# Start-up of the one-hot table lookups in the DLRM tower: table-load semaphores, and the order of table splits, lookups and first kernel-chunk splits on ScalarE and VectorE

A Trainium2 kernel in raw Bass, reviewed for correctness before it was run.

## The reference

~~~python
import numpy as np
import jax
import jax.numpy as jnp
def _softmax(x, axis=-1):
    return jax.nn.softmax(x, axis=axis)
def _gelu(x):
    return jax.nn.gelu(x, approximate=True)
def _silu(x):
    return jax.nn.silu(x)
def _sigmoid(x):
    return jax.nn.sigmoid(x)
def _layernorm(x, axis=-1, eps=1e-05):
    m = jnp.mean(x, axis=axis, keepdims=True)
    v = jnp.var(x, axis=axis, keepdims=True)
    return (x - m) / jnp.sqrt(v + eps)
def _scatter_add(tgt, idx, src, axis=0):
    return tgt.at[idx].add(src)
def _segment_sum(src, seg, n):
    return jax.ops.segment_sum(src, seg, n)
kernel_name = 'mk_dlrm_tower_d1_rec_r8_a5b8d8'
def setup_inputs(seed: int=0):
    np.random.seed(seed)
    _w = jnp.asarray
    def _rec_inputs():
        import jax
        import jax.numpy as jnp
        _tk = jax.random.key(seed)
        dense_ctx = jax.random.normal(jax.random.fold_in(_tk, 190), (512, 16), jnp.float32)
        ids = jnp.stack([jax.random.randint(jax.random.fold_in(_tk, 200 + f), (512,), 0, v, jnp.int32) for f, v in enumerate([1250, 1250, 1250, 1000, 12500, 12500, 1000, 1250, 125000, 1000, 1000, 1250, 1250, 1000, 12500, 12500, 1000, 12500, 1000, 125000, 12500, 1000, 1000, 12500, 1000, 12500, 12500, 1000, 1250, 12500, 1000, 12500])], axis=1)
        tbl_0 = 0.05 * jax.random.normal(jax.random.fold_in(_tk, 500 + 0), (1250, 64), jnp.float32)
        tbl_1 = 0.05 * jax.random.normal(jax.random.fold_in(_tk, 500 + 1), (1250, 64), jnp.float32)
        tbl_2 = 0.05 * jax.random.normal(jax.random.fold_in(_tk, 500 + 2), (1250, 64), jnp.float32)
        tbl_3 = 0.05 * jax.random.normal(jax.random.fold_in(_tk, 500 + 3), (1000, 64), jnp.float32)
        tbl_4 = 0.05 * jax.random.normal(jax.random.fold_in(_tk, 500 + 4), (12500, 64), jnp.float32)
        tbl_5 = 0.05 * jax.random.normal(jax.random.fold_in(_tk, 500 + 5), (12500, 64), jnp.float32)
        tbl_6 = 0.05 * jax.random.normal(jax.random.fold_in(_tk, 500 + 6), (1000, 64), jnp.float32)
        tbl_7 = 0.05 * jax.random.normal(jax.random.fold_in(_tk, 500 + 7), (1250, 64), jnp.float32)
        tbl_8 = 0.05 * jax.random.normal(jax.random.fold_in(_tk, 500 + 8), (125000, 64), jnp.float32)
        tbl_9 = 0.05 * jax.random.normal(jax.random.fold_in(_tk, 500 + 9), (1000, 64), jnp.float32)
        tbl_10 = 0.05 * jax.random.normal(jax.random.fold_in(_tk, 500 + 10), (1000, 64), jnp.float32)
        tbl_11 = 0.05 * jax.random.normal(jax.random.fold_in(_tk, 500 + 11), (1250, 64), jnp.float32)
        tbl_12 = 0.05 * jax.random.normal(jax.random.fold_in(_tk, 500 + 12), (1250, 64), jnp.float32)
        tbl_13 = 0.05 * jax.random.normal(jax.random.fold_in(_tk, 500 + 13), (1000, 64), jnp.float32)
        tbl_14 = 0.05 * jax.random.normal(jax.random.fold_in(_tk, 500 + 14), (12500, 64), jnp.float32)
        tbl_15 = 0.05 * jax.random.normal(jax.random.fold_in(_tk, 500 + 15), (12500, 64), jnp.float32)
        tbl_16 = 0.05 * jax.random.normal(jax.random.fold_in(_tk, 500 + 16), (1000, 64), jnp.float32)
        tbl_17 = 0.05 * jax.random.normal(jax.random.fold_in(_tk, 500 + 17), (12500, 64), jnp.float32)
        tbl_18 = 0.05 * jax.random.normal(jax.random.fold_in(_tk, 500 + 18), (1000, 64), jnp.float32)
        tbl_19 = 0.05 * jax.random.normal(jax.random.fold_in(_tk, 500 + 19), (125000, 64), jnp.float32)
        tbl_20 = 0.05 * jax.random.normal(jax.random.fold_in(_tk, 500 + 20), (12500, 64), jnp.float32)
        tbl_21 = 0.05 * jax.random.normal(jax.random.fold_in(_tk, 500 + 21), (1000, 64), jnp.float32)
        tbl_22 = 0.05 * jax.random.normal(jax.random.fold_in(_tk, 500 + 22), (1000, 64), jnp.float32)
        tbl_23 = 0.05 * jax.random.normal(jax.random.fold_in(_tk, 500 + 23), (12500, 64), jnp.float32)
        tbl_24 = 0.05 * jax.random.normal(jax.random.fold_in(_tk, 500 + 24), (1000, 64), jnp.float32)
        tbl_25 = 0.05 * jax.random.normal(jax.random.fold_in(_tk, 500 + 25), (12500, 64), jnp.float32)
        tbl_26 = 0.05 * jax.random.normal(jax.random.fold_in(_tk, 500 + 26), (12500, 64), jnp.float32)
        tbl_27 = 0.05 * jax.random.normal(jax.random.fold_in(_tk, 500 + 27), (1000, 64), jnp.float32)
        tbl_28 = 0.05 * jax.random.normal(jax.random.fold_in(_tk, 500 + 28), (1250, 64), jnp.float32)
        tbl_29 = 0.05 * jax.random.normal(jax.random.fold_in(_tk, 500 + 29), (12500, 64), jnp.float32)
        tbl_30 = 0.05 * jax.random.normal(jax.random.fold_in(_tk, 500 + 30), (1000, 64), jnp.float32)
        tbl_31 = 0.05 * jax.random.normal(jax.random.fold_in(_tk, 500 + 31), (12500, 64), jnp.float32)
        _rk = jax.random.fold_in(_tk, 7)
        W_top1 = 0.0441942 * jax.random.normal(jax.random.fold_in(_tk, 801), (512, 512), jnp.float32)
        W_top2 = 0.0441942 * jax.random.normal(jax.random.fold_in(_tk, 802), (512, 256), jnp.float32)
        W_top3 = 0.0625 * jax.random.normal(jax.random.fold_in(_tk, 803), (256, 1), jnp.float32)
        b_top1 = jnp.zeros((512,), jnp.float32)
        b_top2 = jnp.zeros((256,), jnp.float32)
        return (dense_ctx, ids, tbl_0, tbl_1, tbl_2, tbl_3, tbl_4, tbl_5, tbl_6, tbl_7, tbl_8, tbl_9, tbl_10, tbl_11, tbl_12, tbl_13, tbl_14, tbl_15, tbl_16, tbl_17, tbl_18, tbl_19, tbl_20, tbl_21, tbl_22, tbl_23, tbl_24, tbl_25, tbl_26, tbl_27, tbl_28, tbl_29, tbl_30, tbl_31, W_top1, b_top1, W_top2, b_top2, W_top3)
    dense_ctx, ids, tbl_0, tbl_1, tbl_2, tbl_3, tbl_4, tbl_5, tbl_6, tbl_7, tbl_8, tbl_9, tbl_10, tbl_11, tbl_12, tbl_13, tbl_14, tbl_15, tbl_16, tbl_17, tbl_18, tbl_19, tbl_20, tbl_21, tbl_22, tbl_23, tbl_24, tbl_25, tbl_26, tbl_27, tbl_28, tbl_29, tbl_30, tbl_31, W_top1, b_top1, W_top2, b_top2, W_top3 = _rec_inputs()
    def _L0_rec_setup():
        import jax, jax.numpy as jnp
        import numpy as np
        B = 256
        NUM_FIELDS = 32
        EMBED = 64
        P = NUM_FIELDS * (NUM_FIELDS - 1) // 2
        _ROW, _COL = np.triu_indices(NUM_FIELDS, k=1)
        ROW_IDX = jnp.asarray(_ROW, dtype=jnp.int32)
        COL_IDX = jnp.asarray(_COL, dtype=jnp.int32)
        key = jax.random.key(seed)
        k1, k2 = jax.random.split(key)
        emb_inputs = jax.random.normal(k1, (B, NUM_FIELDS, EMBED), dtype=jnp.float32)
        fan_in = P * EMBED
        fan_out = EMBED
        std = float(np.sqrt(2.0 / (fan_in + fan_out)))
        kernel = jax.random.normal(k2, (EMBED, P, EMBED), dtype=jnp.float32) * std
        return {'emb_inputs': emb_inputs, 'kernel': kernel}
    _L0_rec_all = _L0_rec_setup()
    _L0_rec_in = {k: v for k, v in _L0_rec_all.items() if k in ('kernel',)}
    del _L0_rec_all
    return {'dense_ctx': dense_ctx, 'ids': ids, 'tbl_0': tbl_0, 'tbl_1': tbl_1, 'tbl_2': tbl_2, 'tbl_3': tbl_3, 'tbl_4': tbl_4, 'tbl_5': tbl_5, 'tbl_6': tbl_6, 'tbl_7': tbl_7, 'tbl_8': tbl_8, 'tbl_9': tbl_9, 'tbl_10': tbl_10, 'tbl_11': tbl_11, 'tbl_12': tbl_12, 'tbl_13': tbl_13, 'tbl_14': tbl_14, 'tbl_15': tbl_15, 'tbl_16': tbl_16, 'tbl_17': tbl_17, 'tbl_18': tbl_18, 'tbl_19': tbl_19, 'tbl_20': tbl_20, 'tbl_21': tbl_21, 'tbl_22': tbl_22, 'tbl_23': tbl_23, 'tbl_24': tbl_24, 'tbl_25': tbl_25, 'tbl_26': tbl_26, 'tbl_27': tbl_27, 'tbl_28': tbl_28, 'tbl_29': tbl_29, 'tbl_30': tbl_30, 'tbl_31': tbl_31, 'W_top1': W_top1, 'b_top1': b_top1, 'W_top2': W_top2, 'b_top2': b_top2, 'W_top3': W_top3, 'L0_rec_kernel': _L0_rec_in['kernel']}
def reference(dense_ctx, ids, tbl_0, tbl_1, tbl_2, tbl_3, tbl_4, tbl_5, tbl_6, tbl_7, tbl_8, tbl_9, tbl_10, tbl_11, tbl_12, tbl_13, tbl_14, tbl_15, tbl_16, tbl_17, tbl_18, tbl_19, tbl_20, tbl_21, tbl_22, tbl_23, tbl_24, tbl_25, tbl_26, tbl_27, tbl_28, tbl_29, tbl_30, tbl_31, W_top1, b_top1, W_top2, b_top2, W_top3, L0_rec_kernel):
    import jax
    import jax.numpy as jnp
    def _L0_rec_ref(emb_inputs, kernel):
        import jax, jax.numpy as jnp
        import numpy as np
        B = 256
        NUM_FIELDS = 32
        EMBED = 64
        P = NUM_FIELDS * (NUM_FIELDS - 1) // 2
        _ROW, _COL = np.triu_indices(NUM_FIELDS, k=1)
        ROW_IDX = jnp.asarray(_ROW, dtype=jnp.int32)
        COL_IDX = jnp.asarray(_COL, dtype=jnp.int32)
        p = emb_inputs[:, ROW_IDX]
        q = emb_inputs[:, COL_IDX]
        return jnp.einsum('bne,hne,bnh->bn', p, kernel, q)
    e = jnp.stack([tbl_0[ids[:, 0]], tbl_1[ids[:, 1]], tbl_2[ids[:, 2]], tbl_3[ids[:, 3]], tbl_4[ids[:, 4]], tbl_5[ids[:, 5]], tbl_6[ids[:, 6]], tbl_7[ids[:, 7]], tbl_8[ids[:, 8]], tbl_9[ids[:, 9]], tbl_10[ids[:, 10]], tbl_11[ids[:, 11]], tbl_12[ids[:, 12]], tbl_13[ids[:, 13]], tbl_14[ids[:, 14]], tbl_15[ids[:, 15]], tbl_16[ids[:, 16]], tbl_17[ids[:, 17]], tbl_18[ids[:, 18]], tbl_19[ids[:, 19]], tbl_20[ids[:, 20]], tbl_21[ids[:, 21]], tbl_22[ids[:, 22]], tbl_23[ids[:, 23]], tbl_24[ids[:, 24]], tbl_25[ids[:, 25]], tbl_26[ids[:, 26]], tbl_27[ids[:, 27]], tbl_28[ids[:, 28]], tbl_29[ids[:, 29]], tbl_30[ids[:, 30]], tbl_31[ids[:, 31]]], axis=1)
    z = _L0_rec_ref(e, L0_rec_kernel)
    z = z.reshape(z.shape[0], -1)
    h = jnp.concatenate([z, dense_ctx], axis=1)
    h = jnp.maximum(h @ W_top1 + b_top1, 0.0)
    h = jnp.maximum(h @ W_top2 + b_top2, 0.0)
    y = h @ W_top3
    return y
_drawn_inputs = setup_inputs
def setup_inputs(seed=0):
    import zlib
    import numpy as np
    out = dict(_drawn_inputs(seed))
    spreads = {'b_top1': (0.0, 0.1), 'b_top2': (0.0, 0.1)}
    factors = {'tbl_0': 8.0,
     'tbl_1': 8.0,
     'tbl_2': 8.0,
     'tbl_3': 8.0,
     'tbl_4': 8.0,
     'tbl_5': 8.0,
     'tbl_6': 8.0,
     'tbl_7': 8.0,
     'tbl_8': 8.0,
     'tbl_9': 8.0,
     'tbl_10': 8.0,
     'tbl_11': 8.0,
     'tbl_12': 8.0,
     'tbl_13': 8.0,
     'tbl_14': 8.0,
     'tbl_15': 8.0,
     'tbl_16': 8.0,
     'tbl_17': 8.0,
     'tbl_18': 8.0,
     'tbl_19': 8.0,
     'tbl_20': 8.0,
     'tbl_21': 8.0,
     'tbl_22': 8.0,
     'tbl_23': 8.0,
     'tbl_24': 8.0,
     'tbl_25': 8.0,
     'tbl_26': 8.0,
     'tbl_27': 8.0,
     'tbl_28': 8.0,
     'tbl_29': 8.0,
     'tbl_30': 8.0,
     'tbl_31': 8.0,
     'L0_rec_kernel': 8.0}
    for name, (base, spread) in spreads.items():
        noise = np.random.default_rng([zlib.crc32(name.encode()), seed]).standard_normal(out[name].shape)
        drawn = base * np.exp(spread * noise) if base else spread * noise
        out[name] = jnp.asarray(drawn.astype(out[name].dtype))
    for name, factor in factors.items():
        out[name] = (out[name] * factor).astype(out[name].dtype)
    return out
~~~

## The kernel before

This version failed with a semaphore race:

~~~text
SemaphoreRace: Activation (I-626) waits for semaphore $105 tables_loaded >= 32, which can be met by SP (I-55) (incremented it to 16), SP (I-56) (incremented it to 32) and also by SP (I-57) (incremented it to 48), SP (I-58) (incremented it to 64): on hardware the wait may pass after either.
~~~

~~~python
from contextlib import ExitStack
import numpy as np
import concourse.bass as bass
from concourse import mybir
F32 = mybir.dt.float32
F32R = mybir.dt.float32r
BF16 = mybir.dt.bfloat16
I32 = mybir.dt.int32
I16 = mybir.dt.int16
ALU = mybir.AluOpType
ACT = mybir.ActivationFunctionType
P = 128
FIELDS = 32
EMBED = 64
BATCH = 512
BT = BATCH // P
NK = FIELDS // 2
DENSE = 16
HID1, HID2 = 512, 256
M1, M2 = HID1 // P, HID2 // P
GROUPS = [(k, j) for k in range(NK) for j in range(k + 1)]
GROUP_C = [[2 * k, 2 * k + 1] if j < k else [2 * k + 1] for k, j in GROUPS]
TILES = [(g, i, c, GROUPS[g][1]) for g, cs in enumerate(GROUP_C) for i, c in enumerate(cs)]
FIRST_TILE = [next(t for t, x in enumerate(TILES) if x[0] == g) for g in range(len(GROUPS))]
NT = len(TILES)
GROUP_END = [sum(k + 1 for k in range(n + 1)) for n in range(NK)]
CHUNK = 16
BLOCKS = CHUNK // 2
NQ = NT // CHUNK
CC = BLOCKS * P
ZT = 64
NZ = NT // ZT
BATCH_T = 4
LOOKED_UP = [0, 1]
GATHERED = [k for k in range(NK) if k not in LOOKED_UP]
TP = 125
PARTS = 3
E_SLOTS, X_SLOTS, R_SLOTS, H_SLOTS, S_SLOTS, T_SLOTS, P_SLOTS = 4, 2, 3, 2, 5, 3, 8
SUM_LAG = 2
Z_LAG = 2
X_LEAD = 13
def z_row(t, i):
    return t // ZT, 32 * (t % BATCH_T) + 2 * ((t % ZT) // BATCH_T) + i
def tile_fields(t):
    _, _, c, j = TILES[t]
    return [(2 * j, c), (2 * j + 1, c)]
def turn(k):
    return 0 if k == 0 else max((k - 1) ** 2, k * k - X_LEAD)
def split_turn(q):
    return q - 10 if q < 2 else 2 * q - 3 if q < S_SLOTS else CHUNK * (q - S_SLOTS + 1) + 2
def dlrm_tower(nc, dense_z, ids, ids_up, row_ids, tables, k_tiles, w1, w2, w3, b1, b2, out):
    rows = {f: tables[f].shape[0] // TP for k in LOOKED_UP for f in (2 * k, 2 * k + 1)}
    max_rows = max(rows.values())
    assert all(rows[f] * TP == tables[f].shape[0] for f in rows)
    lookups = {k: [(i, r) for r in range(max_rows) for i in range(2) if r < rows[2 * k + i]] for k in LOOKED_UP}
    first_lookup = {k: sum(len(lookups[n]) for n in LOOKED_UP if n < k) for k in LOOKED_UP}
    ctx = ExitStack()
    with ctx:
        def sb(name, shape, dt=F32):
            return ctx.enter_context(nc.sbuf_tensor(name, shape, dt))
        def ps(name, shape):
            return ctx.enter_context(nc.psum_tensor(name, shape, F32))
        def sem(name):
            return ctx.enter_context(nc.semaphore(name))
        ids_sb = sb("ids_sb", [P, BT, FIELDS], I32)
        emb = sb("emb", [P, E_SLOTS, BT, 2 * EMBED])
        parts = [sb(f"parts{n}", [TP, PARTS, 2, max_rows * EMBED], BF16) for n in range(len(LOOKED_UP))]
        ids_short = sb("ids_short", [TP, len(rows), BATCH], I16)
        row_ids_sb = sb("row_ids_sb", [TP, len(rows), max_rows])
        ident = sb("ident", [P, P])
        ones_at = sb("ones_at", [P, 62])
        feat = sb("feat", [P, NK, BATCH])
        feat_hi = sb("feat_hi", [P, X_SLOTS, BATCH], F32R)
        feat_lo = sb("feat_lo", [P, X_SLOTS, BATCH], F32R)
        x_hi = sb("x_hi", [P, X_SLOTS, 2, BATCH], F32R)
        x_lo = sb("x_lo", [P, X_SLOTS, 2, BATCH], F32R)
        k_raw = sb("k_raw", [P, R_SLOTS, CC])
        k_hi = sb("k_hi", [P, H_SLOTS, CC], F32R)
        k_lo = sb("k_lo", [P, H_SLOTS, CC], F32R)
        k_st = sb("k_st", [P, S_SLOTS, 2, CC], F32R)
        prod = sb("prod", [P, P_SLOTS, 2, BATCH])
        table = prod[0:TP, P_SLOTS - 3:P_SLOTS, :, :].rearrange("p a b n -> p (a b n)")[
            :, 0:len(rows) * max_rows * EMBED].rearrange("p (n i w) -> p n i w", i=2, w=max_rows * EMBED)
        one_hot = [feat[0:TP, NK - max_rows:NK, :].bitcast(BF16).rearrange("p a (b n) -> p (a b) n", b=2),
                   prod[0:TP, 0:max_rows // 2, :, :].bitcast(BF16).rearrange("p a c (b n) -> p (a c b) n", b=2)]
        z_sb = sb("z_sb", [P, NZ, BATCH])
        w1_sb = sb("w1_sb", [P, NZ, HID1])
        ids_wide = w1_sb[:].bitcast(I32)
        w2_sb = sb("w2_sb", [P, M1, HID2])
        w3_sb = sb("w3_sb", [P, M2])
        b1_sb = sb("b1_sb", [P, M1])
        b2_sb = sb("b2_sb", [P, M2])
        h1_sb = prod[:, 0:2, :, :].rearrange("p a b n -> p (a b) n")
        h2_sb = prod[:, 2, :, :]
        y_sb = sb("y_sb", [1, BATCH])
        t_ps = ps("t_ps", [P, T_SLOTS, 2, BATCH])
        z_ps = ps("z_ps", [P, BATCH])
        f_ps = ps("f_ps", [P, BATCH])
        ids_loaded = sem("ids_loaded")
        consts_made = sem("consts_made")
        zeroed = sem("zeroed")
        ids_wide_loaded = sem("ids_wide_loaded")
        ids_short_made = sem("ids_short_made")
        tables_loaded = sem("tables_loaded")
        part1_made = sem("part1_made")
        rest_made = sem("rest_made")
        part2_made = sem("part2_made")
        part3_made = sem("part3_made")
        one_hot_made = sem("one_hot_made")
        gathered = [sem(f"gathered{i}") for i in range(E_SLOTS)]
        f_transposed = sem("f_transposed")
        f_copied = sem("f_copied")
        fl_made = sem("fl_made")
        xh_placed = sem("xh_placed")
        xl_placed = [sem(f"xl_placed{i}") for i in range(X_SLOTS)]
        k_loaded = [sem(f"k_loaded{i}") for i in range(R_SLOTS)]
        kh_made = sem("kh_made")
        kh_placed = sem("kh_placed")
        kl_made = sem("kl_made")
        kl_placed = [sem(f"kl_placed{i}") for i in range(S_SLOTS)]
        t_made = sem("t_made")
        p_made = sem("p_made")
        summed = sem("summed")
        z_made = sem("z_made")
        w_loaded = sem("w_loaded")
        h1_summed = sem("h1_summed")
        h1_made = sem("h1_made")
        h2_summed = sem("h2_summed")
        h2_made = sem("h2_made")
        y_summed = sem("y_summed")
        y_made = sem("y_made")
        y_stored = sem("y_stored")
        W_DMAS = 2 * NZ + 4
        def tiles_gone(eng, t):
            if t > 0:
                eng.wait_ge(t_made, TILES[t - 1][0] + 1)
        def x_slot_free(eng, k):
            if k >= X_SLOTS:
                eng.wait_ge(t_made, GROUP_END[k - X_SLOTS])
        block = ctx.enter_context(nc.Block())
        @block.sync
        def _(sp):
            sp.dma_start(ids_sb[:], ids.rearrange("(t p) f -> p t f", p=P)).then_inc(ids_loaded, 16)
            sp.dma_start(ids_wide, ids_up.broadcast_to([P, len(rows), BATCH])).then_inc(ids_wide_loaded, 16)
            sp.dma_start(row_ids_sb[:], row_ids).then_inc(ids_wide_loaded, 16)
            def load_tables(k):
                for i in range(2):
                    f = 2 * k + i
                    sp.dma_start(table[:, LOOKED_UP.index(k), i, 0:rows[f] * EMBED],
                                 tables[f].rearrange("(p r) e -> p (r e)", p=TP)).then_inc(tables_loaded, 16)
            def load_k(q):
                if q >= R_SLOTS:
                    sp.wait_ge(kl_made, q - R_SLOTS + 1)
                    sp.wait_ge(kh_placed, 2 * (q - R_SLOTS + 1))
                sp.dma_start(k_raw[:, q % R_SLOTS, :], k_tiles[q]).then_inc(k_loaded[q % R_SLOTS], 16)
            def place_k_lo(q):
                sp.wait_ge(kl_made, q + 1)
                tiles_gone(sp, CHUNK * (q - S_SLOTS + 1))
                s, r = q % S_SLOTS, q % H_SLOTS
                for side, to, of in ((0, slice(64, 128), slice(0, 64)), (1, slice(0, 64), slice(64, 128))):
                    sp.dma_start(k_st[to, s, side, :].bitcast(F32),
                                 k_lo[of, r, :].bitcast(F32)).then_inc(kl_placed[s], 16)
            def place_x_lo(k):
                sp.wait_ge(fl_made, k + 1)
                x_slot_free(sp, k)
                s = k % X_SLOTS
                for i in range(2):
                    for to in (slice(0, 64), slice(64, 128)):
                        sp.dma_start(x_lo[to, s, i, :].bitcast(F32),
                                     feat_lo[64 * i:64 * i + 64, s, :].bitcast(F32)).then_inc(xl_placed[s], 16)
            weights = [(to[:, n, :], of[:, n, :]) for n in range(NZ) for to, of in ((z_sb, dense_z), (w1_sb, w1))]
            weights += [(w2_sb[:], w2), (w3_sb[:], w3), (b1_sb[:], b1), (b2_sb[:], b2)]
            def load_weights():
                if len(weights) == 2 * NZ + 4:
                    sp.wait_ge(ids_short_made, len(LOOKED_UP))
                for to, of in weights[:2]:
                    sp.dma_start(to, of).then_inc(w_loaded, 16)
                del weights[:2]
            events = [(turn(k) + (2 if k > 7 else 0), 2, place_x_lo, k) for k in range(NK)]
            events += [(split_turn(q) + 3, 1, place_k_lo, q) for q in range(NQ)]
            events += [(-110, 0, load_tables, k) for k in LOOKED_UP]
            events += [(-100 if q < R_SLOTS else split_turn(q - R_SLOTS) + 4, 0, load_k, q) for q in range(NQ)]
            for _, _, step, n in sorted(events, key=lambda x: (x[0], x[1], x[3])):
                step(n)
                if step is place_x_lo:
                    load_weights()
            sp.wait_ge(y_made, 1)
            sp.dma_start(out.rearrange("b o -> o b"), y_sb[:]).then_inc(y_stored, 16)
            sp.wait_ge(y_stored, 16)
        @block.gpsimd
        def _(pool):
            pool.wait_ge(zeroed, 1)
            nc.gpsimd.affine_select(out=ident[:], in_=ident[:], compare_op=ALU.not_equal, fill=1.0,
                                    base=0, pattern=[[-1, P]], channel_multiplier=1).then_inc(consts_made, 1)
            pool.wait_ge(ids_loaded, 16)
            for n, k in enumerate(GATHERED):
                if n >= E_SLOTS:
                    pool.wait_ge(f_transposed, GATHERED[n - E_SLOTS] + 1)
                for i in range(2):
                    for t in range(BT):
                        f = 2 * k + i
                        pool.indirect_dma_start(
                            emb[:, n % E_SLOTS, t, EMBED * i:EMBED * (i + 1)], None, tables[f],
                            bass.IndirectOffsetOnAxis(ap=ids_sb[:, t, f:f + 1], axis=0),
                        ).then_inc(gathered[n % E_SLOTS], 16)
        @block.scalar
        def _(act):
            def split_x(k):
                s = k % X_SLOTS
                act.wait_ge(f_transposed, k + 1)
                if k >= X_SLOTS:
                    act.wait_ge(fl_made, k - X_SLOTS + 1)
                nc.scalar.activation(feat_hi[:, s, :], f_ps[:], ACT.Copy).then_inc(f_copied, 1)
                nc.scalar.activation(feat[:, k, :], f_ps[:], ACT.Copy).then_inc(f_copied, 1)
                x_slot_free(act, k)
                for i in range(2):
                    for to in (slice(0, 64), slice(64, 128)):
                        nc.scalar.activation(x_hi[to, s, i, :], f_ps[64 * i:64 * i + 64, :],
                                             ACT.Copy).then_inc(xh_placed, 1)
            def split_k(q):
                raw = k_raw[:, q % R_SLOTS, :]
                act.wait_ge(k_loaded[q % R_SLOTS], 16 * (q // R_SLOTS + 1))
                if q >= H_SLOTS:
                    act.wait_ge(kl_made, q - H_SLOTS + 1)
                nc.scalar.activation(k_hi[:, q % H_SLOTS, :], raw, ACT.Copy).then_inc(kh_made, 1)
                tiles_gone(act, CHUNK * (q - S_SLOTS + 1))
                for side, at in ((0, slice(0, 64)), (1, slice(64, 128))):
                    nc.scalar.activation(k_st[at, q % S_SLOTS, side, :], raw[at, :],
                                         ACT.Copy).then_inc(kh_placed, 1)
            def split_tables(k):
                n = LOOKED_UP.index(k)
                act.wait_ge(tables_loaded, 32 * (n + 1))
                for i in range(2):
                    w = rows[2 * k + i] * EMBED
                    nc.scalar.activation(parts[n][:, 0, i, 0:w], table[:, n, i, 0:w], ACT.Copy).then_inc(part1_made, 1)
                for i in range(2):
                    w = rows[2 * k + i] * EMBED
                    act.wait_ge(rest_made, 2 * n + i + 1)
                    nc.scalar.activation(parts[n][:, 1, i, 0:w], table[:, n, i, 0:w], ACT.Copy).then_inc(part2_made, 1)
            events = [(turn(k), 1, split_x, k) for k in range(NK)]
            events += [(-20, 0, split_tables, k) for k in LOOKED_UP]
            events += [(split_turn(q), 0, split_k, q) for q in range(NQ)]
            for _, _, step, n in sorted(events, key=lambda x: (x[0], x[1], x[3])):
                step(n)
            act.wait_ge(w_loaded, 16 * W_DMAS)
            for m in range(0, M1, 2):
                act.wait_ge(h1_summed, m + 1)
                nc.scalar.activation(h1_sb[:, m, :], t_ps[:, m // 2, m % 2, :], ACT.Relu,
                                     bias=b1_sb[:, m:m + 1]).then_inc(h1_made, 1)
            act.wait_ge(h2_summed, 1)
            nc.scalar.activation(h2_sb[:, 0, :], t_ps[:, 2, 0, :], ACT.Relu,
                                 bias=b2_sb[:, 0:1]).then_inc(h2_made, 1)
            act.wait_ge(y_summed, 1)
            nc.scalar.activation(y_sb[:], f_ps[0:1, :], ACT.Copy).then_inc(y_made, 1)
        @block.vector
        def _(dve):
            nc.vector.memset(ident[:], 0.0).then_inc(zeroed, 1)
            nc.vector.memset(ones_at[:], 0.0).then_inc(zeroed, 1)
            dve.wait_ge(zeroed, 2)
            nc.vector.memset(ones_at[0:64, 30:31], 1.0).then_inc(consts_made, 1)
            nc.vector.memset(ones_at[64:128, 31:32], 1.0).then_inc(consts_made, 1)
            def rest_of_x(k):
                s = k % X_SLOTS
                dve.wait_ge(f_copied, 2 * (k + 1))
                if k >= X_SLOTS:
                    dve.wait_ge(xl_placed[s], 64 * (k // X_SLOTS))
                nc.vector.tensor_tensor(feat_lo[:, s, :], feat[:, k, :], feat_hi[:, s, :].bitcast(F32),
                                        ALU.subtract).then_inc(fl_made, 1)
            def rest_of_k(q):
                s = q % H_SLOTS
                dve.wait_ge(kh_made, q + 1)
                if q >= H_SLOTS:
                    n = q - H_SLOTS
                    dve.wait_ge(kl_placed[n % S_SLOTS], 32 * (n // S_SLOTS + 1))
                nc.vector.tensor_tensor(k_lo[:, s, :], k_raw[:, q % R_SLOTS, :], k_hi[:, s, :].bitcast(F32),
                                        ALU.subtract).then_inc(kl_made, 1)
            def make_one_hot(k, count):
                for n in range(len(lookups[k]))[count]:
                    i, r = lookups[k][n]
                    at = 2 * LOOKED_UP.index(k) + i
                    nc.vector.tensor_scalar(one_hot[LOOKED_UP.index(k)][:, n, :], ids_short[:, at, :],
                                            row_ids_sb[:, at, r:r + 1], None,
                                            ALU.is_equal).then_inc(one_hot_made, 1)
            def begin_lookup(k):
                n = LOOKED_UP.index(k)
                dve.wait_ge(ids_wide_loaded, 32)
                nc.vector.tensor_copy(ids_short[:, 2 * n:2 * n + 2, :],
                                      ids_wide[0:TP, 2 * n:2 * n + 2, :]).then_inc(ids_short_made, 1)
                for i in range(2):
                    w = rows[2 * k + i] * EMBED
                    dve.wait_ge(part1_made, 2 * n + i + 1)
                    nc.vector.tensor_tensor(table[:, n, i, 0:w], table[:, n, i, 0:w], parts[n][:, 0, i, 0:w],
                                            ALU.subtract).then_inc(rest_made, 1)
                dve.wait_ge(ids_short_made, n + 1)
                make_one_hot(k, slice(0, 6))
                for i in range(2):
                    w = rows[2 * k + i] * EMBED
                    dve.wait_ge(part2_made, 2 * n + i + 1)
                    last = nc.vector.tensor_tensor(parts[n][:, 2, i, 0:w], table[:, n, i, 0:w], parts[n][:, 1, i, 0:w],
                                                   ALU.subtract)
                    last.then_inc(part3_made, 1)
                make_one_hot(k, slice(6, None))
            def make_z(n):
                dve.wait_ge(summed, ZT // BATCH_T * (n + 1))
                if n == 0:
                    dve.wait_ge(w_loaded, 16 * W_DMAS)
                nc.vector.tensor_tensor(z_sb[:, n, :], z_ps[:], z_sb[:, n, :],
                                        ALU.add).then_inc(z_made, 1)
            events = [(turn(k) + (2 if k > 7 else 0), 1, rest_of_x, k) for k in range(NK)]
            events += [(split_turn(q) + 2, 0, rest_of_k, q) for q in range(NQ)]
            events += [(ZT * (n + 1) + 4, 2, make_z, n) for n in range(NZ)]
            for k in LOOKED_UP:
                events.append((-20 if k == LOOKED_UP[0] else 0, 0, begin_lookup, k))
            events.sort(key=lambda x: (x[0], x[1], x[3]))
            for g, (k, j) in enumerate(GROUPS):
                while events and events[0][0] <= FIRST_TILE[g]:
                    _, _, step, n = events.pop(0)
                    step(n)
                dve.wait_ge(t_made, g + 1)
                if g >= P_SLOTS:
                    last = FIRST_TILE[g - P_SLOTS + 1] - 1
                    dve.wait_ge(summed, last // BATCH_T + 1)
                n = len(GROUP_C[g])
                nc.vector.tensor_tensor(
                    prod[:, g % P_SLOTS, 0:n, :], t_ps[:, g % T_SLOTS, 0:n, :],
                    feat[:, j:j + 1, :].broadcast_to([P, n, BATCH]), ALU.mult).then_inc(p_made, 1)
            for _, _, step, n in events:
                step(n)
            for m in range(1, M1, 2):
                dve.wait_ge(h1_summed, m + 1)
                nc.vector.tensor_scalar(h1_sb[:, m, :], t_ps[:, m // 2, m % 2, :], b1_sb[:, m:m + 1], 0.0,
                                        ALU.add, ALU.max).then_inc(h1_made, 1)
            dve.wait_ge(h2_summed, 2)
            nc.vector.tensor_scalar(h2_sb[:, 1, :], t_ps[:, 2, 1, :], b2_sb[:, 1:2], 0.0,
                                    ALU.add, ALU.max).then_inc(h2_made, 1)
        @block.tensor
        def _(pe):
            def look_up_fields(k):
                n = LOOKED_UP.index(k)
                if k > 0:
                    pe.wait_ge(xh_placed, 4 * k)
                for part, made in enumerate((part1_made, part2_made, part3_made)):
                    pe.wait_ge(made, 2 * (n + 1))
                    for at, (i, r) in enumerate(lookups[k]):
                        if part == 0:
                            pe.wait_ge(one_hot_made, first_lookup[k] + at + 1)
                        last = nc.tensor.matmul(
                            f_ps[EMBED * i:EMBED * (i + 1), :], parts[n][:, part, i, EMBED * r:EMBED * (r + 1)],
                            one_hot[n][:, at, :], start=(r == 0 and part == 0),
                            stop=(r == rows[2 * k + i] - 1 and part == PARTS - 1),
                            tile_position=(0, EMBED * i))
                last.then_inc(f_transposed, 1)
            def transpose_fields(k):
                n = GATHERED.index(k)
                if n == 0:
                    pe.wait_ge(consts_made, 3)
                pe.wait_ge(gathered[n % E_SLOTS], 128 * (n // E_SLOTS + 1))
                if k > 0:
                    pe.wait_ge(xh_placed, 4 * k)
                for t in range(BT):
                    last = nc.tensor.transpose(f_ps[:, P * t:P * (t + 1)], emb[:, n % E_SLOTS, t, :],
                                               ident[:])
                last.then_inc(f_transposed, 1)
            def contract(g):
                k, j = GROUPS[g]
                if j == 0:
                    pe.wait_ge(xh_placed, 4 * (k + 1))
                    pe.wait_ge(xl_placed[k % X_SLOTS], 64 * (k // X_SLOTS + 1))
                if g >= T_SLOTS:
                    pe.wait_ge(p_made, g - T_SLOTS + 1)
                for i, c in enumerate(GROUP_C[g]):
                    t = FIRST_TILE[g] + i
                    q = t // CHUNK
                    if t % CHUNK == 0:
                        pe.wait_ge(kh_placed, 2 * (q + 1))
                        pe.wait_ge(kl_placed[q % S_SLOTS], 32 * (q // S_SLOTS + 1))
                    b = t % CHUNK // 2
                    weights = k_st[:, q % S_SLOTS, t % 2, P * b:P * (b + 1)]
                    nc.tensor.matmul(t_ps[:, g % T_SLOTS, i, :], weights, x_hi[:, k % X_SLOTS, c % 2, :],
                                     start=True, stop=False)
                    last = nc.tensor.matmul(t_ps[:, g % T_SLOTS, i, :], weights, x_lo[:, k % X_SLOTS, c % 2, :],
                                            start=False, stop=True)
                last.then_inc(t_made, 1)
            def sum_batch(m):
                t0 = BATCH_T * m
                n, at = t0 // ZT, t0 % ZT // BATCH_T
                pe.wait_ge(p_made, TILES[t0 + BATCH_T - 1][0] + 1)
                if at == 0 and n > 0:
                    pe.wait_ge(z_made, n)
                for t in range(t0, t0 + BATCH_T):
                    g, i, _, _ = TILES[t]
                    a = 32 * (t % BATCH_T)
                    last = nc.tensor.matmul(z_ps[a:a + 32, :], ones_at[:, 30 - 2 * at:62 - 2 * at],
                                            prod[:, g % P_SLOTS, i, :], start=(at == 0),
                                            stop=(at == ZT // BATCH_T - 1), tile_position=(0, a))
                last.then_inc(summed, 1)
            turns = [(turn(k), k) for k in range(NK)]
            m = 0
            for g in range(len(GROUPS)):
                while turns and turns[0][0] <= FIRST_TILE[g]:
                    k = turns.pop(0)[1]
                    (look_up_fields if k in LOOKED_UP else transpose_fields)(k)
                contract(g)
                while m < NT // BATCH_T and (TILES[BATCH_T * (m + 1) - 1][0]
                                             <= g - SUM_LAG - Z_LAG * (m * BATCH_T % ZT == 0)):
                    sum_batch(m)
                    m += 1
            while BATCH_T * m < NT:
                sum_batch(m)
                m += 1
            pe.wait_ge(w_loaded, 16 * W_DMAS)
            pe.wait_ge(p_made, len(GROUPS))
            for n in range(NZ):
                pe.wait_ge(z_made, n + 1)
                for i in range(M1):
                    last = nc.tensor.matmul(t_ps[:, i // 2, i % 2, :], w1_sb[:, n, P * i:P * (i + 1)],
                                            z_sb[:, n, :], start=(n == 0), stop=(n == NZ - 1))
                    if n == NZ - 1:
                        last.then_inc(h1_summed, 1)
            pe.wait_ge(h1_made, M1)
            for m in range(M2):
                for i in range(M1):
                    last = nc.tensor.matmul(t_ps[:, 2, m, :], w2_sb[:, i, P * m:P * (m + 1)], h1_sb[:, i, :],
                                            start=(i == 0), stop=(i == M1 - 1))
                last.then_inc(h2_summed, 1)
            pe.wait_ge(h2_made, M2)
            for m in range(M2):
                last = nc.tensor.matmul(f_ps[0:1, :], w3_sb[:, m:m + 1], h2_sb[:, m, :],
                                        start=(m == 0), stop=(m == M2 - 1))
            last.then_inc(y_summed, 1)
def kernel(**inputs):
    import concourse.bacc as bacc
    from concourse.bass_utils import run_bass_kernel_spmd
    pair_at = {rc: n for n, rc in enumerate(zip(*np.triu_indices(FIELDS, k=1)))}
    k_in = np.asarray(inputs["L0_rec_kernel"])
    w1_in = np.asarray(inputs["W_top1"])
    dense_in = np.asarray(inputs["dense_ctx"])
    n_pairs = k_in.shape[1]
    k_tiles = np.zeros((NQ, 2, EMBED, BLOCKS, 2, EMBED), k_in.dtype)
    w1 = np.zeros((P, NZ, HID1), w1_in.dtype)
    dense_z = np.zeros((P, NZ, BATCH), dense_in.dtype)
    free = 0
    for t in range(NT):
        for i, rc in enumerate(tile_fields(t)):
            n, row = z_row(t, i)
            if rc in pair_at:
                k_tiles[t // CHUNK, t % 2, :, t % CHUNK // 2, i, :] = k_in[:, pair_at[rc], :]
                w1[row, n] = w1_in[pair_at[rc]]
            else:
                w1[row, n] = w1_in[n_pairs + free]
                dense_z[row, n] = dense_in[:, free]
                free += 1
    looked_up = [2 * k + i for k in LOOKED_UP for i in range(2)]
    rows = [inputs[f"tbl_{f}"].shape[0] // TP for f in looked_up]
    row_ids = np.zeros((TP, len(rows), max(rows)), np.float32)
    for n, r in enumerate(rows):
        row_ids[:, n, :r] = np.arange(TP * r).reshape(TP, r)
    arrays = {
        "dense_z": dense_z,
        "ids": np.ascontiguousarray(inputs["ids"]),
        "ids_up": np.ascontiguousarray(np.asarray(inputs["ids"])[:, looked_up].T)[None],
        "row_ids": row_ids,
        **{f"tbl_{f}": np.ascontiguousarray(inputs[f"tbl_{f}"]) for f in range(FIELDS)},
        "k_tiles": k_tiles.reshape(NQ, P, CC),
        "w1": w1,
        "w2": np.ascontiguousarray(np.asarray(inputs["W_top2"]).reshape(M1, P, HID2).transpose(1, 0, 2)),
        "w3": np.ascontiguousarray(np.asarray(inputs["W_top3"]).reshape(M2, P).T),
        "b1": np.ascontiguousarray(np.asarray(inputs["b_top1"]).reshape(M1, P).T),
        "b2": np.ascontiguousarray(np.asarray(inputs["b_top2"]).reshape(M2, P).T),
    }
    nc = bacc.Bacc("TRN2", target_bir_lowering=False, num_devices=1)
    ap = {n: nc.dram_tensor(n, a.shape, mybir.dt.from_np(a.dtype), kind="ExternalInput").ap()
          for n, a in arrays.items()}
    y = nc.dram_tensor("y", (BATCH, 1), F32, kind="ExternalOutput").ap()
    dlrm_tower(nc, ap["dense_z"], ap["ids"], ap["ids_up"], ap["row_ids"], [ap[f"tbl_{f}"] for f in range(FIELDS)], ap["k_tiles"],
               ap["w1"], ap["w2"], ap["w3"], ap["b1"], ap["b2"], y)
    return run_bass_kernel_spmd(nc, [arrays], core_ids=[0]).results[0]["y"]
~~~

## The change

The embeddings of the first four fields are looked up by one-hot matmuls against tables held in SBUF as three bf16 parts. The change gives each looked-up field pair its own table-load semaphore, so that a ScalarE wait covers exactly the two DMAs it needs. It also interleaves the two table splits with the first two kernel-chunk splits, in the same order on ScalarE and VectorE, so that the first chunk is ready before the second pair's lookup begins.

~~~diff
--- before.py
+++ after.py
@@ -46,9 +46,9 @@
     return [(2 * j, c), (2 * j + 1, c)]
 def turn(k):
     return 0 if k == 0 else max((k - 1) ** 2, k * k - X_LEAD)
 def split_turn(q):
-    return q - 10 if q < 2 else 2 * q - 3 if q < S_SLOTS else CHUNK * (q - S_SLOTS + 1) + 2
+    return 7 * q - 16 if q < 2 else 2 * q - 3 if q < S_SLOTS else CHUNK * (q - S_SLOTS + 1) + 2
 def dlrm_tower(nc, dense_z, ids, ids_up, row_ids, tables, k_tiles, w1, w2, w3, b1, b2, out):
     rows = {f: tables[f].shape[0] // TP for k in LOOKED_UP for f in (2 * k, 2 * k + 1)}
     max_rows = max(rows.values())
     assert all(rows[f] * TP == tables[f].shape[0] for f in rows)
@@ -100,9 +100,9 @@
         consts_made = sem("consts_made")
         zeroed = sem("zeroed")
         ids_wide_loaded = sem("ids_wide_loaded")
         ids_short_made = sem("ids_short_made")
-        tables_loaded = sem("tables_loaded")
+        tables_loaded = [sem(f"tables_loaded{i}") for i in range(len(LOOKED_UP))]
         part1_made = sem("part1_made")
         rest_made = sem("rest_made")
         part2_made = sem("part2_made")
         part3_made = sem("part3_made")
@@ -146,9 +146,9 @@
             def load_tables(k):
                 for i in range(2):
                     f = 2 * k + i
                     sp.dma_start(table[:, LOOKED_UP.index(k), i, 0:rows[f] * EMBED],
-                                 tables[f].rearrange("(p r) e -> p (r e)", p=TP)).then_inc(tables_loaded, 16)
+                                 tables[f].rearrange("(p r) e -> p (r e)", p=TP)).then_inc(tables_loaded[LOOKED_UP.index(k)], 16)
             def load_k(q):
                 if q >= R_SLOTS:
                     sp.wait_ge(kl_made, q - R_SLOTS + 1)
                     sp.wait_ge(kh_placed, 2 * (q - R_SLOTS + 1))
@@ -228,18 +228,18 @@
                     nc.scalar.activation(k_st[at, q % S_SLOTS, side, :], raw[at, :],
                                          ACT.Copy).then_inc(kh_placed, 1)
             def split_tables(k):
                 n = LOOKED_UP.index(k)
-                act.wait_ge(tables_loaded, 32 * (n + 1))
+                act.wait_ge(tables_loaded[n], 32)
                 for i in range(2):
                     w = rows[2 * k + i] * EMBED
                     nc.scalar.activation(parts[n][:, 0, i, 0:w], table[:, n, i, 0:w], ACT.Copy).then_inc(part1_made, 1)
                 for i in range(2):
                     w = rows[2 * k + i] * EMBED
                     act.wait_ge(rest_made, 2 * n + i + 1)
                     nc.scalar.activation(parts[n][:, 1, i, 0:w], table[:, n, i, 0:w], ACT.Copy).then_inc(part2_made, 1)
             events = [(turn(k), 1, split_x, k) for k in range(NK)]
-            events += [(-20, 0, split_tables, k) for k in LOOKED_UP]
+            events += [(8 * n - 20, 0, split_tables, k) for n, k in enumerate(LOOKED_UP)]
             events += [(split_turn(q), 0, split_k, q) for q in range(NQ)]
             for _, _, step, n in sorted(events, key=lambda x: (x[0], x[1], x[3])):
                 step(n)
             act.wait_ge(w_loaded, 16 * W_DMAS)
@@ -280,9 +280,9 @@
                     at = 2 * LOOKED_UP.index(k) + i
                     nc.vector.tensor_scalar(one_hot[LOOKED_UP.index(k)][:, n, :], ids_short[:, at, :],
                                             row_ids_sb[:, at, r:r + 1], None,
                                             ALU.is_equal).then_inc(one_hot_made, 1)
-            def begin_lookup(k):
+            def look_up(k):
                 n = LOOKED_UP.index(k)
                 dve.wait_ge(ids_wide_loaded, 32)
                 nc.vector.tensor_copy(ids_short[:, 2 * n:2 * n + 2, :],
                                       ids_wide[0:TP, 2 * n:2 * n + 2, :]).then_inc(ids_short_made, 1)
@@ -308,10 +308,9 @@
                                         ALU.add).then_inc(z_made, 1)
             events = [(turn(k) + (2 if k > 7 else 0), 1, rest_of_x, k) for k in range(NK)]
             events += [(split_turn(q) + 2, 0, rest_of_k, q) for q in range(NQ)]
             events += [(ZT * (n + 1) + 4, 2, make_z, n) for n in range(NZ)]
-            for k in LOOKED_UP:
-                events.append((-20 if k == LOOKED_UP[0] else 0, 0, begin_lookup, k))
+            events += [(8 * n - 20, 0, look_up, k) for n, k in enumerate(LOOKED_UP)]
             events.sort(key=lambda x: (x[0], x[1], x[3]))
             for g, (k, j) in enumerate(GROUPS):
                 while events and events[0][0] <= FIRST_TILE[g]:
                     _, _, step, n = events.pop(0)
~~~

## The check

The check is the build for the chip, then a run in the instruction-level simulator with its race detector on. The run must end, and the outputs must be finite and agree with the reference within bounds. The ways it can end:

A. it passes
B. a data race: two accesses to the same memory (SBUF, PSUM or DRAM) that nothing orders, a PSUM bank conflict among them
C. a semaphore race: a wait that different increments can meet, or an increment or clear that is not ordered with a wait and can change what the wait sees
D. deadlock or hang: instructions wait on each other for ever, whether the build finds the cycle, the simulator stops, or the run times out
E. NaN or inf turns up in an output or on the way
F. wrong values: finite, but they differ from the reference by more than the check allows
G. a read of memory that was never written or still holds another tile's data, or an access out of bounds
H. the build refuses the kernel: no space, an operand or instruction that the hardware rules do not allow, or a check of the builder such as low-precision accumulation
I. the chip stops the program with an error

## The review, before the run

**Table semaphores.** `load_tables(k)` issues two DMAs, each adding 16 to `tables_loaded[LOOKED_UP.index(k)]`, and nothing else increments that semaphore. `act.wait_ge(tables_loaded[n], 32)` therefore needs both. The Trainium skill's page on DMA says that DMAs in flight on a shared semaphore can fill each other's count; the split removes that here.

The other DMA counts also close:
- `ids_wide_loaded` is 2×16 against 32, and `w_loaded` is 12×16 against `16 * W_DMAS`.
- `gathered` is 8×16 per round, and the next round waits on `f_transposed`.
- `kl_placed` is 32 per use. Reuse waits in `tiles_gone`, behind PE's own wait.
- `xl_placed` is 64 per use. Reuse waits in `x_slot_free`.
- `k_loaded` is 16 per use. The reload waits for `kl_made` and `kh_placed`.
- `h1_made` and `h2_made` mix two engines but are awaited only at their totals. `consts_made` is awaited at 3 of 3.

**Order of the queues (least trusted).** `split_turn` gives -16, -9, 1, 3, 5, 18, 34 and so on.
- ScalarE: split_tables(0) at -20, split_k(0) at -16, split_tables(1) at -12, split_k(1) at -9, then split_x(0), split_x(1).
- VectorE: look_up(0) at -20, rest_of_k(0) at -14, look_up(1) at -12, rest_of_k(1) at -7, then rest_of_x(0), rest_of_x(1).
- SP: tables, chunks 0 to 2, place_k_lo(0) at -13, load_k(3) at -12, place_k_lo(1) at -6, load_k(4) at -5.

Each `rest_made` wait in split_tables(1) meets a look_up(1) that precedes everything needing split_k(1). rest_of_k(0) needs only split_k(0), which comes before split_tables(1). With the old keys, split_tables(1) stood before split_k(0), while the second lookup stood behind rest_of_k(0). That was a cycle, and the new keys remove it. SP's order is unchanged, and its first wait needs only `kl_made >= 1`.

PE's look_up_fields(0) needs only lookup 0. look_up_fields(1) adds `xh_placed >= 4`, from split_x(0), which needs `f_transposed >= 1`.

Further on, split_k(5) at 18 needs tiles 0 to 15 gone, that is `t_made >= 10`, and no later ScalarE step feeds those contractions. make_z(0) comes before group 38. The sixteenth batch sum is issued after contract(37), which needs only `p_made >= 35`. Reuse of a `prod` slot at g needs sums issued by about contract(g-2). No cycle found.

**Aliases.**
- `table` covers `prod` slots 5 to 7: 2560 of 3072 columns. Its last reads are finished through `part2_made` and `part3_made`, before group 5 writes.
- `one_hot[1]` is `prod` slots 0 to 4: 20 rows, 18 used. PE reads them before contract(0), and group 0's product waits on `t_made`.
- `one_hot[0]` is `feat` 6 to 15: 20 rows. split_x(6) waits for `f_transposed >= 7`.
- `ids_wide` lies in `w1_sb`. The first weight load waits for `ids_short_made >= 2`, which look_up(1) gives before rest_of_x(0), so place_x_lo(0) cannot block it.

**VectorE reading its own writes.** `ids_short` is awaited through `ids_short_made`. The in-place `table` remainder returns through `rest_made`, ScalarE and `part2_made`.

**PSUM.** `f_ps`, `z_ps` and `t_ps` take 1+1+6 banks. The lookup's two accumulation groups write partitions 0–63 and 64–127. The skill's PSUM page clears written-bits per bank and quadrant, so neither start flag disturbs the other group. ScalarE's last reads of `f_ps` are covered by `pe.wait_ge(xh_placed, 4 * k)`. In the tail, ScalarE and VectorE read different banks.

**Layout and numerics.** Table row p·rows+r matches `row_ids`. Rows are 10, 10, 10 and 8, and the short field stops at r=7. Ids reach 1249 and fit int16. Three bf16 parts carry an fp32 value. Every matmul reads only the columns that were written.

**Build.** The instructions are the same as in the version that already reached the race check, apart from order and one more semaphore.

Chances: A 0.87, B 0.03, C 0.03, D 0.03, E 0.005, F 0.015, G 0.01, H 0.005, I 0.005.
Forecast: A

## The result

The version passed the check.

## Why

**The table wait.** The earlier run decides this one. Its report says that `tables_loaded >= 32` could be met by SP (I-55) and SP (I-56) "and also by SP (I-57) (incremented it to 48), SP (I-58) (incremented it to 64)". Four loads of 16 shared one count, so 32 did not say which two tables had landed.

Now each pair's two loads increment `tables_loaded[LOOKED_UP.index(k)]`, and `act.wait_ge(tables_loaded[n], 32)` asks for everything that semaphore will ever receive. Leaving 32 * (n + 1) on the split semaphores would have hung the second pair at 64, which nothing reaches (not run).

`part1_made`, `rest_made` and `part2_made` still serve both pairs as running totals. Each is incremented by one in-order compute engine, so a value names the instructions that made it. The Trainium skill's page on DMA says that DMA completion is not FIFO per issuing engine, which is why the same style failed for the loads.

**The two queues.** The sort keys now give these orders:

- ScalarE: split_tables(0) at -20, split_k(0) at -16, split_tables(1) at -12, split_k(1) at -9.
- VectorE: look_up(0) at -20, rest_of_k(0) at -14, look_up(1) at -12, rest_of_k(1) at -7.

They match step for step. Within a pair, ScalarE makes both part-1 copies before `act.wait_ge(rest_made, 2 * n + i + 1)`, and VectorE makes the remainders before waiting for `part2_made`. The hand-offs alternate and neither side waits for something behind itself.

The old keys did not match. On ScalarE, split_tables(1) at -20 stood before split_k(0) at -10. On VectorE, rest_of_k(0) at -8 stood before the second lookup at 0. So split_tables(1) would wait at `rest_made` 3 for that lookup, the lookup stood behind rest_of_k(0), and rest_of_k(0) waited for `kh_made` 1 from split_k(0), behind split_tables(1). That is a deadlock by reading. The earlier run reported the semaphore race, so it is not run.

Moving split_tables(1) to -12 without moving the second lookup would not have been enough. With the second lookup still at 0, rest_of_k(1) at -7 precedes it and needs split_k(1) at -9, which stands behind split_tables(1) (not run). By the same reading, moving `split_turn(0)` is not needed for correctness. With -10 kept and both new -12 keys, both engines would do the two table steps first and the two chunks after.

**SP and TensorE.** SP still runs place_k_lo(0), load_k(3), place_k_lo(1), load_k(4), in the old order, now at -13, -12, -6 and -5. TensorE's look_up_fields(0) needs nothing from pair 1, so `xh_placed >= 4` can be reached before look_up_fields(1) writes `f_ps` again.

**Borrowed memory.** The second lookup now runs before chunk 1's remainder, but its scratch keeps its ordering. `table` in `prod` slots 5 to 7 and `one_hot[1]` in slots 0 to 4 are read before any product overwrites them, because look_up_fields(1), which waits for `part3_made` and `one_hot_made`, precedes contract(0) on TensorE, and each product on VectorE waits on `t_made`. `w1_sb` is refilled only after `sp.wait_ge(ids_short_made, len(LOOKED_UP))`.

The pass shows that order, values and build rules held together. It does not show whether the interleaving saves time, nor which single edit would have passed alone.

## On a chip

Nothing shown runs this kernel on a chip, so its speed and its exact rounding there are open. By the code, `x_hi` and `feat_hi` are rounded by separate ScalarE instructions from the same PSUM values, and the low part is taken from `feat_hi`; the split relies on both rounding alike on the chip, as it does for `k_st` and `k_hi`.

## The review in hindsight

The forecast was right. The step that decided it was listing the sorted keys as numbers for ScalarE, VectorE and SP, and then checking the `rest_made` waits of split_tables(1) and the `kh_made` wait of rest_of_k(0) against what stood ahead of their producers. That answered the deadlock question for these start-up steps, and it also found a cycle in the earlier version that its race report did not mention. Counting two loads of 16 per semaphore against the wait of 32 closed the race.

The review did not separate the edits that remove the cycle from the one that only moves chunk 0 forward. It says "the new keys remove it", while, by reading, the -12 keys for the second table split and the second lookup would be enough. That did not affect the forecast.

## What to carry to other kernels

When several DMAs share a semaphore, check that each wait asks for everything issued on it so far; if later DMAs may already be in flight, give each awaited group its own semaphore. When queues are built by sorting keys, write out the resulting order for each engine, and check that no wait's producer stands behind something that needs a later step of the waiter. A reported race can hide a deadlock in the same lines, so trace the order again after repairing the count.
